# A change to a kernel

A Trainium2 kernel in Tile for eight cores. Each change is traced through the code before it is run; then its result is given, and at the end why.

## The inputs

From the reference program:

~~~python
kernel_name = 'mk_adaln_d1_jaxref_r8_ad37ce'
~~~

The reference program's inputs, by name, type and shape, before any split over the cores:

~~~text
L0_attn_hidden_states: bfloat16 [1, 1024, 512]
L0_attn_W_in: bfloat16 [2048, 512]
L0_attn_conv_w: bfloat16 [1024, 4]
L0_attn_conv_b: bfloat16 [1024]
L0_attn_Wx: bfloat16 [64, 1024]
L0_attn_dt_ln_w: bfloat16 [32]
L0_attn_b_ln_w: bfloat16 [16]
L0_attn_c_ln_w: bfloat16 [16]
L0_attn_Wdt: bfloat16 [1024, 32]
L0_attn_dt_bias: bfloat16 [1024]
L0_attn_A: bfloat16 [1024, 16]
L0_attn_D_param: bfloat16 [1024]
L0_attn_W_out: bfloat16 [512, 1024]
L0_ffn_weight: bfloat16 [512, 512]
L0_ffn_lora_A: bfloat16 [8, 512, 16]
L0_ffn_lora_B: bfloat16 [8, 16, 512]
L0_ffn_gw1: bfloat16 [32, 512]
L0_ffn_gb1: bfloat16 [32]
L0_ffn_ln_gamma: bfloat16 [32]
L0_ffn_ln_beta: bfloat16 [32]
L0_ffn_gw2: bfloat16 [8, 32]
L0_ffn_gb2: bfloat16 [8]
L0_c: bfloat16 [1, 512]
L0_wmod: bfloat16 [512, 3072]
~~~

## The kernel

This version passes the check below.

~~~python
import concourse.bass as bass
import concourse.tile as tile
from concourse import mybir
from concourse.libnrt import get_dma_mask_from_physical, logical_to_physical_core_id
from concourse.replica_groups import CoreAddress
BF = mybir.dt.bfloat16
H = mybir.dt.float16
F32 = mybir.dt.float32
U32 = mybir.dt.uint32
ALU = mybir.AluOpType
ACTF = mybir.ActivationFunctionType
AX = mybir.AxisListType
ALL8 = ("core_a", "core_b", "hbm")
def input_shard_spec():
    return {
        "L0_attn_hidden_states": (None, ALL8, None),
        "L0_wmod": (None, ALL8),
        "L0_attn_conv_w": (ALL8, None),
        "L0_attn_conv_b": (ALL8,),
        "L0_attn_Wdt": (ALL8, None),
        "L0_attn_dt_bias": (ALL8,),
        "L0_attn_A": (ALL8, None),
        "L0_attn_D_param": (ALL8,),
        "L0_attn_W_out": (None, ALL8),
        "L0_attn_Wx": (None, ALL8),
        "L0_ffn_weight": ("hbm", ("core_a", "core_b")),
    }
NB = 16
LAST = 15
EVB = (6, 9, 12, 15)
US = (0, 1, 4, 7, 10, 13)
EC_DVE = (6, 9, 12, 15)
TAPS = (((1, -2), (0, -1), (1, -1), (0, 0)), ((0, -1), (1, -1), (0, 0), (1, 0)))
def kernel(tc, ins, outs):
    nc = tc.nc
    out = outs[0]
    x_d = ins["L0_attn_hidden_states"][0, :, :]
    win = ins["L0_attn_W_in"]
    V, S, G, T, SP = nc.vector, nc.scalar, nc.gpsimd, nc.tensor, nc.sync
    pn_d = nc.dram_tensor("pn_d", [32, 2, 8, 64], H)
    with (
        tc.sbuf_pool(name="sb", bufs=1) as sb,
        tc.sbuf_pool(name="ring", bufs=3) as ring,
        tc.psum_pool(name="ps", bufs=1) as ps,
    ):
        def t(name, shape, dt=BF, pool=sb, **k):
            return pool.tile(shape, dt, name=name, **k)
        ps_a = tc.psum_pool(name="psa", bufs=1)
        mmp = [ps_a.__enter__()]
        def mm(name, shape, dt=F32):
            return mmp[0].tile(shape, dt, name=name, tag="mm", bufs=4)
        def tp(name, shape, dt):
            return mmp[0].tile(shape, dt, name=name, tag="tp", bufs=2)
        def warm(n, cols=512):
            p = mm("warm", [128, 512])
            for _ in range(n):
                T.matmul(p[:, 0:cols], lhsT=ones[:, 0:128], rhs=ones[:, 0:cols], start=True, stop=True)
        modall = t("modall", [128, 8, 3], F32)
        hA_all = t("hA_all", [128, 8, 2, 128], H)
        hB_all = t("hB_all", [128, 8, 128], H)
        hC_all = t("hC_all", [128, 8, 128], H)
        u_all = t("u_all", [128, 8, 128], H)
        dt_all = t("dt_all", [32, 8, 128], H)
        bc_all = t("bc_all", [32, 8, 128], H)
        dB_all = t("dB_all", [128, 8, 320], H)
        dB2_all = t("dB2_all", [128, 8, 256], H)
        dB3_all = [t(f"dB3_all{i}", [128, 8, 256], H) for i in range(3)]
        dC_all = [t(f"dC_all{i}", [128, 8, 3, 128], H) for i in range(2)]
        y_all = t("y_all", [128, 8, 128], H)
        woT = t("woT", [128, 8, 512], H)
        wf_all = t("wf_all", [128, 8, 256], H)
        wx_all = t("wx_all", [128, 8, 64], H)
        cnt_all = t("cnt_all", [128, 8, 2], F32)
        out_all = t("out_all", [128, 8, 512])
        cc_cm = tc.collective(
            replica_groups=[list(range(8))],
            shared_outs=[modall[:], hA_all[:], hB_all[:], hC_all[:], u_all[:], dt_all[:], bc_all[:], dB_all[:], dB2_all[:], *[d_[:] for d_ in dB3_all + dC_all], pn_d[:, :, :, :], y_all[:], cnt_all[:], out_all[:], woT[:], wf_all[:], wx_all[:]],
            sems=22,
        )
        cc = cc_cm.__enter__()
        s_mod, s_ha, s_hb, s_hc, s_u, s_dt, s_db, s_db2, s_db3, s_db4, s_db5, s_dc, s_dc2, s_pd, s_y, s_c, s_near, s_f1, s_f2, s_wo, s_bc, s_wx = cc.sems
        def bcast(dst, src, sem, pat="R p f -> S p R f", a2a=False):
            inc = cc.remote_dma_broadcast_einops(dst, src, remote_sem=sem, **({"rearrange": pat} if a2a else {"repeat": pat}))
            cc.wait_inc(sem, inc, acquire=[dst])
        ms = tc.manual_schedule()
        ms.__enter__()
        bc = lambda ap, n: ap.unsqueeze(0).broadcast_to([128, n])
        cT = t("cT", [128, 4])
        S.dma_start(out=cT[:], in_=ins["L0_c"][:, :].rearrange("o (k p) -> p (o k)", p=128))
        x_sb = t("x_sb", [128, 512])
        SP.dma_start(out=x_sb[:], in_=x_d[:, :])
        wm = t("wm", [128, 4, 384])
        SP.dma_start(out=wm[:], in_=ins["L0_wmod"][:, :].rearrange("(k p) j -> p k j", p=128))
        pid = SP.partition_id()
        wi = t("wi", [128, 2, 512])
        wsrc = win[:, :].rearrange("(g c) h -> c g h", g=2)
        SP.dma_start(out=wi[:], in_=wsrc[bass.ds(pid * 128, 128), :, :])
        cw = t("cw", [128, 5])
        SP.dma_start(out=cw[:, 0:4], in_=ins["L0_attn_conv_w"][:, :])
        SP.dma_start(out=cw[:, 4:5], in_=ins["L0_attn_conv_b"][:].unsqueeze(1))
        wx = t("wx", [64, 128])
        SP.dma_start(out=wx[:], in_=ins["L0_attn_Wx"][:, :])
        wdt = t("wdt", [128, 32])
        SP.dma_start(out=wdt[:], in_=ins["L0_attn_Wdt"][:, :])
        gw1 = t("gw1", [32, 512])
        SP.dma_start(out=gw1[:], in_=ins["L0_ffn_gw1"][:, :])
        par = t("par", [128, 18])
        SP.dma_start(out=par[:, 0:16], in_=ins["L0_attn_A"][:, :])
        SP.dma_start(out=par[:, 16:17], in_=ins["L0_attn_dt_bias"][:].unsqueeze(1))
        SP.dma_start(out=par[:, 17:18], in_=ins["L0_attn_D_param"][:].unsqueeze(1))
        lnw = t("lnw", [128, 64])
        SP.dma_start(out=lnw[:, 0:32], in_=bc(ins["L0_attn_dt_ln_w"][:], 32))
        SP.dma_start(out=lnw[:, 32:48], in_=bc(ins["L0_attn_b_ln_w"][:], 16))
        SP.dma_start(out=lnw[:, 48:64], in_=bc(ins["L0_attn_c_ln_w"][:], 16))
        rp = t("rp", [128, 104])
        SP.dma_start(out=rp[:, 0:32], in_=bc(ins["L0_ffn_gb1"][:], 32))
        SP.dma_start(out=rp[:, 32:64], in_=bc(ins["L0_ffn_ln_gamma"][:], 32))
        SP.dma_start(out=rp[:, 64:96], in_=bc(ins["L0_ffn_ln_beta"][:], 32))
        SP.dma_start(out=rp[:, 96:104], in_=bc(ins["L0_ffn_gb2"][:], 8))
        gwb = t("gwb", [128, 256])
        SP.dma_start(out=gwb[:], in_=bc(ins["L0_ffn_gw2"][:, :].rearrange("e j -> (e j)"), 256))
        wo = t("wo", [128, 4, 128])
        SP.dma_start(out=wo[:], in_=ins["L0_attn_W_out"][:, :].rearrange("(k p) d -> p k d", p=128))
        wf = t("wf", [128, 2, 128])
        SP.dma_start(out=wf[:], in_=ins["L0_ffn_weight"][:, :].rearrange("(k p) d -> p k d", p=128))
        lb = t("lb", [128, 512])
        SP.dma_start(out=lb[:], in_=ins["L0_ffn_lora_B"][:, :, :].rearrange("e r o -> (e r) o"))
        ident = t("ident", [128, 128])
        G.memset(ident[:], 1.0)
        G.affine_select(out=ident[:], in_=ident[:], compare_op=ALU.is_equal, fill=0.0, base=0, pattern=[[-1, 128]], channel_multiplier=1)
        sel0 = t("sel0", [32, 128], H)
        G.memset(sel0[:], 1.0)
        G.affine_select(out=sel0[:], in_=sel0[:], compare_op=ALU.is_equal, fill=0.0, base=0, pattern=[[0, 128]], channel_multiplier=1)
        ones = t("ones", [128, 512], H)
        V.memset(ones[:], 1.0)
        nhalf = t("nhalf", [128, 4], F32)
        V.memset(nhalf[:], -0.5)
        u_raw = t("u_raw", [128, 2, 514], H)
        V.memset(u_raw[:, :, 0:2], 0.0)
        hPs = [t(f"hP{i}", [128, 514], H) for i in range(4)]
        for h_ in hPs:
            V.memset(h_[:, 0:1], 0.0)
        wxm = t("wxm", [128, 64], H)
        p_sb = t("p_sb", [128, 67], F32)
        V.memset(p_sb[:, 32:33], (32 * 1e-6) ** 0.5)
        V.memset(p_sb[:, 49:50], (16 * 1e-6) ** 0.5)
        V.memset(p_sb[:, 66:67], (16 * 1e-6) ** 0.5)
        hid = t("hid", [128, 33], F32)
        V.memset(hid[:, 32:33], (32 * 1e-5) ** 0.5)
        warm(7)
        cs1 = t("cs1", [128, 4], F32)
        S.activation(cs1[:], cT[:], ACTF.Silu)
        st = t("sta", [128, 6], F32)
        V.bn_stats(out=st[:], in_=x_sb[:])
        csil = t("csil", [128, 4, 2])
        V.tensor_copy(csil[:, :, 0], cs1[:])
        mva = t("mva", [128, 2], F32)
        V.bn_aggr(out=mva[:], in_=st[:])
        V.tensor_tensor(out=csil[:, :, 1], in0=cs1[:], in1=csil[:, :, 0], op=ALU.subtract)
        vea = t("vea", [128, 1], F32)
        V.tensor_scalar_add(vea[:], mva[:, 1:2], 1e-5)
        idh = t("idh", [128, 128], H)
        V.tensor_copy(idh[:], ident[:])
        id64 = t("id64", [128, 64], H)
        rsa = t("rsa", [128, 1], F32)
        G.tensor_tensor(out=rsa[:], in0=vea[:], in1=nhalf[:, 0:1], op=ALU.pow)
        pm = mm("pm", [128, 3, 2])
        for j in range(3):
            for k in range(4):
                T.matmul(pm[:, j, :], lhsT=wm[:, k, j * 128:(j + 1) * 128], rhs=csil[:, k, :], start=(k == 0), stop=(k == 3))
        warm(1, 256)
        xn = t("xn", [128, 512], H)
        pTs = [mm("pT", [128, 2, 128], H) for _ in range(2)]
        xTs = [t(f"xT{i}", [128, 2, 128], H) for i in range(2)]
        for i in range(2):
            V.tensor_scalar(out=xn[:, i * 256:i * 256 + 256], in0=x_sb[:, i * 256:i * 256 + 256], scalar1=mva[:, 0:1], scalar2=rsa[:], op0=ALU.subtract, op1=ALU.mult)
            for k in range(2):
                T.transpose(pTs[i][:, k, :], xn[:, (2 * i + k) * 128:(2 * i + k + 1) * 128], idh[:])
        x_out = lambda i: xTs[i][:].rearrange("c k (p j) -> c k j p", p=2)
        x_in = lambda i: pTs[i][:].rearrange("c k (j p) -> c k j p", p=2)
        S.copy(x_out(0), x_in(0))
        msb = t("msb", [128, 3], F32)
        V.tensor_reduce(out=msb[:], in_=pm[:], axis=AX.X, op=ALU.add)
        V.tensor_copy(x_out(1), x_in(1))
        bcast(modall[:], msb[:], s_mod)
        bcast(hA_all[:], xTs[0][:], s_ha, "R p k f -> S p R k f")
        bcast(hB_all[:], xTs[1][:, 0, :], s_hb)
        bcast(hC_all[:], xTs[1][:, 1, :], s_hc)
        gbo = t("gbo", [128, 2], F32)
        mod = modall[:].rearrange("p r j -> p (r j)")
        pws = [tp("pw_", [128, 2, 2, 128], BF) for _ in range(2)]
        for k in range(4):
            for g in range(2):
                T.transpose(pws[k // 2][:, k % 2, g, :], wi[:, g, k * 128:(k + 1) * 128], ident[:])
        wTs = [t(f"wT{i}", [128, 2, 2, 128], H) for i in range(2)]
        V.tensor_copy(wTs[0][:], pws[0][:])
        S.copy(wTs[1][:], pws[1][:])
        pwx = mm("pwx", [128, 64], BF)
        T.transpose(pwx[:], wx[:], ident[0:64, 0:64])
        S.copy(wxm[:], pwx[:])
        bcast(wx_all[:], wxm[:], s_wx)
        cwf = t("cwf", [128, 5], F32)
        G.tensor_copy(cwf[:], cw[:])
        dg = t("dg", [128, 4, 128], H)
        bd = lambda dst, ident_, src, k, w: G.tensor_tensor(out=dst, in0=ident_.unsqueeze(1).broadcast_to([128, k, w]), in1=src.unsqueeze(2).broadcast_to([128, k, w]), op=ALU.mult)
        bd(dg[:], idh[:], cwf[:, 0:4], 4, 128)
        cap1 = t("cap1", [128, 4], F32)
        V.tensor_scalar_add(cap1[:], mod[:, 4:8], 1.0)
        sav = t("sav", [128, 4], H)
        V.tensor_copy(sav[:], mod[:, 0:4])
        wS = t("wS", [128, 4, 2, 128], H)
        for k in range(4):
            V.tensor_scalar_mul(wS[:, k, :, :], wTs[k // 2][:, k % 2, :, :], cap1[:, k:k + 1])
        pwd = mm("pwd", [32, 128], BF)
        T.transpose(pwd[:], wdt[:], ident[:])
        ptg = tp("ptg", [128, 4, 32], BF)
        for k in range(4):
            T.transpose(ptg[:, k, :], gw1[:, k * 128:(k + 1) * 128], ident[0:32, 0:32])
        warm(1)
        psb = mm("psb", [128, 2])
        for g in range(2):
            for k in range(4):
                T.matmul(psb[:, g:g + 1], lhsT=wTs[k // 2][:, k % 2, g, :], rhs=sav[:, k:k + 1], start=(k == 0), stop=(k == 3))
        warm(1, 256)
        bsb = t("bsb", [128, 2], F32)
        V.tensor_copy(bsb[:], psb[:])
        wdtT = t("wdtT", [32, 128], H)
        V.tensor_copy(wdtT[:], pwd[:])
        gT = t("gT", [128, 4, 32], F32)
        gmean = t("gmean", [128, 4], F32)
        gTc = t("gTc", [128, 4, 32], F32)
        Wr = t("Wr", [128, 4, 32], H)
        Wrc = t("Wrc", [128, 4, 32], H)
        bv = t("bv", [128, 32], F32)
        V.tensor_copy(gT[:], ptg[:])
        V.tensor_reduce(out=gmean[:], in_=gT[:], axis=AX.X, op=ALU.add)
        V.scalar_tensor_tensor(out=gTc[:], in0=gmean[:].unsqueeze(2).broadcast_to([128, 4, 32]), scalar=-1.0 / 32, in1=gT[:], op0=ALU.mult, op1=ALU.add)
        gm = t("gm", [128, 2, 4], F32)
        sg = t("sg", [128, 2, 4], F32)
        gag = t("gag", [128, 2, 4], F32)
        cbp1 = t("cbp1", [128, 4], F32)
        gv = mod.rearrange("p (b w c) -> p b w c", b=2, w=3)[:, :, 2, :]
        G.tensor_scalar(out=sg[:], in0=gv, scalar1=0.0, scalar2=2.0, op0=ALU.is_ge, op1=ALU.mult)
        G.tensor_scalar(out=sg[:], in0=sg[:], scalar1=-1.0, scalar2=None, op0=ALU.add)
        G.tensor_tensor(out=gm[:], in0=gv, in1=sg[:], op=ALU.mult)
        G.tensor_scalar(out=gm[:], in0=gm[:], scalar1=0.25, scalar2=None, op0=ALU.max)
        G.tensor_tensor(out=gag[:], in0=sg[:], in1=gm[:], op=ALU.mult)
        G.tensor_scalar(out=cbp1[:], in0=mod[:, 16:20], scalar1=1.0, scalar2=None, op0=ALU.add)
        cv2 = t("cv2", [128, 4, 4], H)
        cv2v = cv2[:].rearrange("p k (a b) -> p k a b", a=2)
        G.tensor_scalar(out=cv2v[:, :, 0, :], in0=cbp1[:].unsqueeze(2).broadcast_to([128, 4, 2]), scalar1=-1.0, scalar2=None, op0=ALU.mult)
        G.tensor_copy(cv2v[:, :, 1, :], mod[:, 12:16].unsqueeze(2).broadcast_to([128, 4, 2]))
        gTh = t("gTh", [128, 4, 32], H)
        G.tensor_copy(gTh[:], gTc[:])
        idpc = t("idpc", [128, 128], H)
        G.tensor_copy(idpc[:].rearrange("t (j p) -> t j p", p=2), idh[:].rearrange("t (p j) -> t j p", p=2))
        idtc = t("idtc", [128, 128], H)
        G.tensor_copy(idtc[:].rearrange("t (p j) -> t p j", p=2), idh[:].rearrange("t (j p) -> t p j", p=2))
        G.tensor_tensor(out=id64[:], in0=idh[:, 0:64], in1=idh[:, 64:128], op=ALU.add)
        SP.dma_start(out=gbo[:], in_=gag[:, 1, bass.ds((pid % 2) * 2, 2)])
        dga = t("dga", [128, 4, 128], H)
        dgb = t("dgb", [128, 4, 128], H)
        dgo = t("dgo", [128, 2, 128], H)
        for k in range(4):
            G.tensor_scalar(out=dga[:, k, :], in0=idh[:], scalar1=gag[:, 0, k:k + 1], scalar2=0.125, op0=ALU.mult, op1=ALU.mult)
        bd(dgb[:], idh[:], gag[:, 1, :], 4, 128)
        def proj(p, g, hf, ks):
            for k in ks:
                src = hA_all[:, :, k, :] if k < 2 else (hB_all, hC_all)[k - 2][:]
                T.matmul(p[:], lhsT=wS[:, k, g, :], rhs=src[:, hf * 4:hf * 4 + 4, :].rearrange("c r (p j) -> c p r j", p=2), start=(k == 0), stop=(k == 3))
        pus = [mm("pu", [128, 2, 4, 64]) for _ in range(2)]
        proj(pus[0], 0, 0, (0, 1))
        proj(pus[1], 0, 1, (0, 1))
        proj(pus[0], 0, 0, (2,))
        proj(pus[1], 0, 1, (2,))
        proj(pus[0], 0, 0, (3,))
        proj(pus[1], 0, 1, (3,))
        S.activation(u_raw[:, :, 2:258], pus[0][:].rearrange("d p r j -> d p (r j)"), ACTF.Identity, bias=bsb[:, 0:1])
        V.tensor_scalar(out=u_raw[:, :, 258:514], in0=pus[1][:].rearrange("d p r j -> d p (r j)"), scalar1=bsb[:, 0:1], scalar2=None, op0=ALU.add)
        u = t("u", [128, 8, 128], H)
        for hf in range(2):
            cv = mm("cv", [128, 2, 256])
            for p in range(2):
                for k, (q, sh) in enumerate(TAPS[p]):
                    lo = 2 + sh + 256 * hf
                    T.matmul(cv[:, p, :], lhsT=dg[:, k, :], rhs=u_raw[:, q, lo:lo + 256], start=(k == 0), stop=(k == 3))
            S.activation(u[:, hf * 4:hf * 4 + 4, :].rearrange("d r (p j) -> d p r j", p=2), cv[:].rearrange("d p (r j) -> d p r j", j=64), ACTF.Silu, bias=cwf[:, 4:5])
        bcast(u_all[:], u[:], s_u, "R p S f -> S p R f", a2a=True)
        rpf = t("rpf", [128, 104], F32)
        G.tensor_copy(rpf[:], rp[:])
        ids = t("ids", [128, 128])
        G.tensor_scalar(out=ids[:], in0=ident[:], scalar1=1.0 / 256, scalar2=None, op0=ALU.mult)
        msk = t("msk", [128, 8], F32)
        G.memset(msk[:], 1.0)
        G.affine_select(out=msk[:], in_=msk[:], compare_op=ALU.is_ge, fill=0.0, base=0, pattern=[[-16, 8]], channel_multiplier=1)
        G.affine_select(out=msk[:], in_=msk[:], compare_op=ALU.is_ge, fill=0.0, base=15, pattern=[[16, 8]], channel_multiplier=-1)
        iot = t("iot", [128, 2, 8], U32)
        G.iota(iot[:], pattern=[[0, 2], [1, 8]], base=0, channel_multiplier=0, allow_small_or_imprecise_dtypes=True)
        bd(dgo[:], idh[:], gbo[:], 2, 128)
        V.tensor_tensor(out=Wr[:], in0=gTc[:], in1=cbp1[:].unsqueeze(2).broadcast_to([128, 4, 32]), op=ALU.mult)
        parf = t("parf", [128, 18], F32)
        V.tensor_copy(parf[:], par[:])
        dgD = t("dgD", [128, 128], H)
        V.tensor_scalar_mul(dgD[:], idh[:], parf[:, 17:18])
        gbm = t("gbm", [128, 1], F32)
        gbn = t("gbn", [128, 32], F32)
        gs = t("gs", [128, 2, 512], H)
        for hf in range(2):
            pg = mm("pg", [128, 2, 4, 64])
            proj(pg, 1, hf, range(4))
            S.activation(gs[:, :, hf * 256:hf * 256 + 256], pg[:].rearrange("d p r j -> d p (r j)"), ACTF.Silu, bias=bsb[:, 1:2])
        pwo = mm("pwo", [128, 512])
        for k in range(4):
            T.matmul(pwo[:, k * 128:(k + 1) * 128], lhsT=wo[:, k, :], rhs=dga[:, k, :], start=True, stop=True)
        wom = t("wom", [128, 512], H)
        S.copy(wom[:], pwo[:])
        pp = mm("pp", [128, 64])
        for b in range(8):
            T.matmul(pp[:], lhsT=u_all[:, b, :], rhs=wx_all[:, b, :], start=(b == 0), stop=(b == 7))
        pgb = mm("pgb", [128, 512])
        for k in range(4):
            T.matmul(pgb[:, k * 128:(k + 1) * 128], lhsT=ones[:, 0:128], rhs=dgb[:, k, :], start=True, stop=True)
        SEG = ((0, 32, 0), (33, 49, 32), (50, 66, 48))
        V.tensor_copy(p_sb[:, 0:32], pp[:, 0:32])
        s3 = t("s3", [128, 3], F32)
        r3 = t("r3", [128, 3], F32)
        junk = t("junk", [128, 67], F32)
        pn = t("pn", [128, 64], H)
        def sumsq(i):
            a, b, _ = SEG[i]
            V.scalar_tensor_tensor(out=junk[:, a:b + 1], in0=p_sb[:, a:b + 1], scalar=1.0 / (b - a), in1=p_sb[:, a:b + 1], op0=ALU.mult, op1=ALU.mult, accum_out=s3[:, i:i + 1])
        def scale(i):
            a, b, o = SEG[i]
            V.scalar_tensor_tensor(out=pn[:, o:o + b - a], in0=p_sb[:, a:b], scalar=r3[:, i:i + 1], in1=lnw[:, o:o + b - a], op0=ALU.mult, op1=ALU.mult)
        sumsq(0)
        G.tensor_tensor(out=r3[:, 0:1], in0=s3[:, 0:1], in1=nhalf[:, 0:1], op=ALU.pow)
        V.tensor_copy(p_sb[:, 33:67].rearrange("p (a b) -> p a b", a=2)[:, :, 0:16], pp[:, 32:64].rearrange("p (a b) -> p a b", a=2))
        sumsq(1)
        sumsq(2)
        sp0 = t("sp0", [128, 1], F32)
        S.activation(sp0[:], nhalf[:, 0:1], ACTF.Softplus)
        pgs = t("pgs", [128, 512], H)
        S.activation(pgs[:], pgb[:], ACTF.Copy, scale=1.0 / 16)
        G.tensor_tensor(out=r3[:, 1:3], in0=s3[:, 1:3], in1=nhalf[:, 0:2], op=ALU.pow)
        scale(0)
        ppd = tp("ppd", [32, 128], H)
        T.transpose(ppd[:], pn[:, 0:32], idh[:])
        dtT = t("dtT", [32, 128], H)
        V.tensor_copy(dtT[:], ppd[:])
        bcast(dt_all[:], dtT[:], s_dt)
        scale(1)
        scale(2)
        ppb = tp("ppb", [32, 128], H)
        T.transpose(ppb[:], pn[:, 32:64], idh[:])
        pS = mm("pS", [128, 64])
        for k in range(4):
            T.matmul(pS[:, 0:32], lhsT=ones[:, 0:128], rhs=Wr[:, k, :], start=(k == 0), stop=(k == 3))
        for k in range(4):
            T.matmul(pS[:, 32:64], lhsT=cv2[:, k, 2:3].broadcast_to([128, 128]), rhs=gTh[:, k, :], start=(k == 0), stop=(k == 3))
        bcT = t("bcT", [32, 128], H)
        V.tensor_copy(bcT[:], ppb[:])
        bcast(bc_all[:], bcT[:], s_bc)
        BG = t("BG", [128, 16], F32)
        jg = t("jg", [128, 5, 2], F32)
        p3 = lambda lo: pn[:, lo + 1:lo + 16].rearrange("p (a b) -> p a b", b=3)[:, :, 1:3]
        V.tensor_copy(BG[:, 1:16], pn[:, 33:48])
        V.scalar_tensor_tensor(out=jg[:], in0=p3(32), scalar=1.0, in1=p3(48), op0=ALU.mult, op1=ALU.mult, accum_out=BG[:, 0:1])
        dB = t("dB", [128, 320], H)
        dB2 = t("dB2", [128, 4, 256], H)
        CG = t("CG", [128, 6], F32)
        idp = idh[:].rearrange("t (p j) -> t j p", p=2)
        V.tensor_tensor(out=dB[:, 192:320].rearrange("t (n j) -> t n j", n=2), in0=id64[:].unsqueeze(1).broadcast_to([128, 2, 64]), in1=BG[:, 2:4].unsqueeze(2).broadcast_to([128, 2, 64]), op=ALU.mult)
        V.tensor_scalar_mul(dB[:, 0:64], id64[:], BG[:, 0:1])
        V.tensor_scalar_mul(dB[:, 64:192].rearrange("t (j p) -> t j p", p=2), idp, BG[:, 1:2])
        pCt = tp("pCt", [128, 16], F32)
        T.matmul(pCt[:], lhsT=idpc[:], rhs=pn[:, 48:64], start=True, stop=True)
        bcast(dB_all[:], dB[:], s_db)
        bcast(pn_d[:, :, :, :], bcT[:].rearrange("n (p j) -> n p j", p=2), s_pd, "R n p j -> S n p R j")
        BG3 = BG[:, 4:16].rearrange("p (a b) -> p a b", b=3)
        dC = t("dC", [128, 6, 128], H)
        def build_b(lo, hi):
            k = hi - lo
            bd(dB2[:, lo:hi, 0:128], idpc[:], BG3[:, lo:hi, 0], k, 128)
            G.tensor_tensor(out=dB2[:, lo:hi, 128:256].rearrange("t a (b j) -> t a b j", b=2), in0=id64[:].unsqueeze(1).unsqueeze(1).broadcast_to([128, k, 2, 64]), in1=BG3[:, lo:hi, 1:3].unsqueeze(3).broadcast_to([128, k, 2, 64]), op=ALU.mult)
        build_b(0, 1)
        bcast(dB2_all[:], dB2[:, 0, :], s_db2)
        def send_b(i):
            bcast(dB3_all[i][:], dB2[:, 1 + i, :], (s_db3, s_db4, s_db5)[i])
        def send_c(i):
            bcast(dC_all[i][:], dC[:, 3 * i:3 * i + 3, :], (s_dc, s_dc2)[i], "R p n f -> S p R n f")
        V.tensor_reduce(out=gbm[:], in_=rpf[:, 0:32], axis=AX.X, op=ALU.add)
        V.scalar_tensor_tensor(out=gbn[:], in0=gbm[:].broadcast_to([128, 32]), scalar=-1.0 / 32, in1=rpf[:, 0:32], op0=ALU.mult, op1=ALU.add)
        V.scalar_tensor_tensor(out=Wrc[:], in0=pS[:, 0:32].unsqueeze(1).broadcast_to([128, 4, 32]), scalar=-1.0 / 512, in1=Wr[:], op0=ALU.mult, op1=ALU.add)
        V.tensor_tensor(out=bv[:], in0=pS[:, 32:64], in1=gbn[:], op=ALU.add)
        V.tensor_copy(CG[:, 0:1], pCt[:, 0:1])
        V.tensor_copy(CG[:, 1:6], pCt[:, 1:16].rearrange("p (a b) -> p a b", b=3)[:, :, 0])
        lbs = t("lbs", [128, 512], H)
        dtv = dt_all[:].rearrange("k r (p j) -> k p r j", p=2)
        bcv = bc_all[:].rearrange("k r (p j) -> k p r j", p=2)
        pwf = mm("pwf", [128, 256])
        for k in range(2):
            T.matmul(pwf[:, k * 128:(k + 1) * 128], lhsT=wf[:, k, :], rhs=dgo[:, k, :], start=True, stop=True)
        wfm = t("wfm", [128, 256], H)
        S.copy(wfm[:], pwf[:])
        pds = [mm("pd", [128, 8, 64]) for _ in range(2)]
        for p in (1, 0):
            T.matmul(pds[p][:], lhsT=wdtT[:], rhs=dtv[:, p, :, :], start=True, stop=True)
        pb0 = [mm("pb0", [128, 8, 64]) for _ in range(2)]
        for p in range(2):
            T.matmul(pb0[p][:], lhsT=sel0[:], rhs=bcv[:, p, :, :], start=True, stop=True)
        delta = t("delta", [128, 2, 512], F32)
        delta2 = t("delta2", [128, 512], F32)
        du = t("du", [128, 8, 128], H)
        par64 = lambda tile_, p: tile_[:, :, p * 64:p * 64 + 64]
        v64 = lambda ap: ap.rearrange("d (r j) -> d r j", j=64)
        for p in (1, 0):
            S.activation(delta[:, p, :], pds[p][:].rearrange("d r j -> d (r j)"), ACTF.Softplus, bias=parf[:, 16:17])
            V.tensor_tensor(out=par64(du, p), in0=v64(delta[:, p, :]), in1=par64(u, p), op=ALU.mult)
        G.tensor_tensor(out=delta2[:], in0=delta[:, 0, :], in1=delta[:, 1, :], op=ALU.add)
        build_b(1, 4)
        bd(dC[:], idtc[:], CG[:], 6, 128)
        pnf = pn_d[:, :, :, :].rearrange("q p r j -> q (p r j)")
        Cs = {}
        la = t("la", [128, 4, 8, 16])
        for n in [n for n in range(NB) if n not in US]:
            if n == 11:
                for k in range(4):
                    SP.dma_start(out=la[:, k, :, :], in_=ins["L0_ffn_lora_A"][:, k * 128:(k + 1) * 128, :].rearrange("e p r -> p e r"))
            d_ = t("Cb", [128, 1024], H, ring, tag="Cb", bufs=6)
            SP.dma_start(out=d_[:], in_=pnf[16 + n, :].unsqueeze(0).broadcast_to([128, 1024]))
            Cs[n] = d_[:].rearrange("d (p f) -> d p f", p=2)
        ae, a2, bE, bO, m1s, hcs, hO = {}, {}, {}, {}, {}, {}, {}
        pys = [ps.tile([128, 512], F32, name=f"py{i}", tag=f"y{i}", bufs=1) for i in range(2)]
        for p in range(2):
            T.matmul(v64(pys[p][:]), lhsT=dgD[:], rhs=par64(u, p), start=True, stop=False, skip_group_check=True)
        pdT = tp("pdT", [128, 8, 128], H)
        for r in range(8):
            T.transpose(pdT[:, r, :], du[:, r, :], idh[:])
        ps_a.__exit__(None, None, None)
        ps_b = tc.psum_pool(name="psb", bufs=1)
        psb_ = ps_b.__enter__()
        def exps(n, parts):
            sc = parf[:, n:n + 1]
            for c in parts:
                if c == "u":
                    ae[n] = t("au", [128, 512, 2], F32, ring, tag="au", bufs=2)
                    S.activation(ae[n][:].rearrange("d k p -> d p k"), delta[:], ACTF.Exp, scale=sc)
                elif c == "e":
                    ae[n] = t("ae", [128, 2, 512], H, ring, tag="ae", bufs=5)
                    S.activation(ae[n][:], delta[:], ACTF.Exp, scale=sc)
                else:
                    a2[n] = t("a2", [128, 512], F32, ring, tag="a2", bufs=4)
                    S.activation(a2[n][:], delta2[:], ACTF.Exp, scale=sc)
        def diag(n, p, r):
            sl = slice(p * 64, p * 64 + 64)
            if n < 4:
                o = 192 + (n - 2) * 64 if n else 0
                return dB_all[sl, r, o:o + 64]
            o = 128 + ((n - 1) % 3 - 1) * 64
            return dB2_all[sl, r, o:o + 64] if n < 7 else dB3_all[(n - 7) // 3][sl, r, o:o + 64]
        def pb(n, dst, p, stop):
            for r in range(8):
                T.matmul(dst[:, r, :], lhsT=duT[p * 64:p * 64 + 64, r, :], rhs=diag(n, p, r), start=(stop or r == 0), stop=stop, skip_group_check=True)
        def pbU(n):
            bO[n] = psb_.tile([128, 8, 128], F32, name="bU", tag="bu", bufs=1)
            for r in range(8):
                d_ = dB_all[:, r, 64:192] if n == 1 else dB2_all[:, r, 0:128] if n == 4 else dB3_all[(n - 7) // 3][:, r, 0:128]
                T.matmul(bO[n][:, r, :], lhsT=duT[:, r, :], rhs=d_, start=True, stop=True, skip_group_check=True)
        def pbE(n):
            bE[n] = psb_.tile([128, 8, 64], F32, name="bE", tag="pt" if n == 3 else "be", bufs=1)
            pb(n, bE[n], 0, True)
        def pbO(n):
            bO[n] = psb_.tile([128, 8, 64], F32, name="bO", tag="bo", bufs=2)
            pb(n, bO[n], 1, False)
        def evac_b(n):
            bEs = t("bEs", [128, 512], H, ring, tag="bEs", bufs=2)
            S.copy(bEs[:], bE[n][:].rearrange("d r j -> d (r j)"))
            bE[n] = bEs[:].rearrange("d (r j) -> d r j", j=64)
        def m1(n):
            m1s[n] = t("m1", [128, 512], H, ring, tag="m1", bufs=3)
            V.tensor_tensor(out=m1s[n][:], in0=ae[n][:, 1, :], in1=bE[n].rearrange("d r j -> d (r j)") if n in EVB else bE[n][:].rearrange("d r j -> d (r j)"), op=ALU.mult)
        def addm(n):
            T.matmul(bO[n][:].rearrange("d r j -> d (r j)"), lhsT=idh[:], rhs=m1s[n][:], start=False, stop=True, skip_group_check=True)
        def ec(n):
            (V if n in EC_DVE else G).tensor_tensor(out=Cs[n][:, 0, :], in0=Cs[n][:, 0, :], in1=ae[n][:, 0, :], op=ALU.mult)
        def scanU(n, lo=0, hi=512):
            if lo == 0:
                hO[n] = t("hU", [128, 512, 2], H, ring, tag="hU", bufs=3)
            tv = lambda ap: ap[:, lo:hi, :].rearrange("d k p -> d (k p)")
            src = b0[:] if n == 0 else bO[n][:].rearrange("d r (j p) -> d (r j) p", p=2)
            V.tensor_tensor_scan(out=tv(hO[n][:]), data0=tv(ae[n][:]), data1=tv(src), initial=0.0 if lo == 0 else hO[n][:, lo - 1, 1:2], op0=ALU.mult, op1=ALU.add)
        def scanP(n, lo=0, hi=512):
            hO[n] = hPs[n % 4]
            h_ = hO[n]
            src = bO[n][:].rearrange("d r j -> d (r j)")
            V.tensor_tensor_scan(out=h_[:, 1 + lo:1 + hi], data0=a2[n][:, lo:hi], data1=src[:, lo:hi], initial=0.0 if lo == 0 else h_[:, lo:lo + 1], op0=ALU.mult, op1=ALU.add)
        def cmul(n, eng, p, lo=0, hi=512):
            if n not in hcs:
                hcs[n] = t("hc", [128, 2, 512], H, ring, tag="hc", bufs=4)
            eng.tensor_tensor(out=hcs[n][:, p, lo:hi], in0=hO[n][:, p + lo:p + hi], in1=Cs[n][:, p, lo:hi], op=ALU.mult)
        def acc(n, ps_=(0, 1)):
            for p in ps_:
                T.matmul(pys[p][:], lhsT=idh[:], rhs=hcs[n][:, p, :], start=False, stop=(n == LAST), skip_group_check=True)
        def transU(n):
            pht = psb_.tile([128, 8, 128], H, name="pht", tag="pt", bufs=1)
            for r in range(8):
                T.transpose(pht[:, r, :], hO[n][:, r * 64:r * 64 + 64, :].rearrange("d j p -> d (j p)"), idh[:])
            hcs[n] = t("hcT", [128, 8, 128], H, ring, tag="hcT", bufs=4)
            return pht
        def evacU(n, pht):
            S.copy(hcs[n][:], pht[:])
        def accU(n):
            for p in range(2):
                for r in range(8):
                    T.matmul(pys[p][:, r * 64:r * 64 + 64], lhsT=hcs[n][:, r, :], rhs=dC_all[US.index(n) // 3][:, r, US.index(n) % 3, p * 64:p * 64 + 64], start=False, stop=False, skip_group_check=True)
        duT = t("duT", [128, 8, 128], H)
        b0 = t("b0", [128, 512, 2], H)
        for p in (1, 0):
            V.tensor_tensor(out=v64(b0[:, :, p]), in0=pb0[p][:], in1=par64(du, p), op=ALU.mult)
        ae[0] = t("au", [128, 512, 2], F32, ring, tag="au", bufs=2)
        for hf in range(2):
            c = slice(hf * 256, hf * 256 + 256)
            S.activation(ae[0][:, c, :].rearrange("d k p -> d p k"), delta[:, :, c], ACTF.Exp, scale=parf[:, 0:1])
        S.copy(duT[:], pdT[:])
        exps(1, "u")
        exps(2, "e")
        exps(3, "e")
        exps(2, "2")
        exps(3, "2")
        exps(5, "e")
        exps(4, "u")
        scanU(0, 0, 256)
        scanU(0, 256, 512)
        ec(2)
        ec(3)
        G.tensor_tensor(out=lbs[:], in0=pgs[:], in1=lb[:], op=ALU.mult)
        pbU(1)
        pbE(2)
        pbE(3)
        for r in range(8):
            T.matmul(pys[0][:, r * 64:r * 64 + 64], lhsT=duT[0:64, r, :], rhs=diag(0, 0, r), start=False, stop=False, skip_group_check=True)
        pbO(2)
        pbO(3)
        scanU(1)
        m1(2)
        addm(2)
        pht = transU(0)
        m1(3)
        addm(3)
        evacU(0, pht)
        pbU(4)
        pbE(5)
        exps(6, "e")
        pht = transU(1)
        evacU(1, pht)
        scanP(2)
        scanP(3)
        cmul(2, G, 0)
        cmul(2, G, 1)
        ec(5)
        cmul(3, G, 0)
        cmul(3, G, 1)
        send_b(0)
        send_c(0)
        for u in US[2:]:
            a, b = u + 1, u + 2
            more = u + 3 < NB
            m1(a)
            pbO(a)
            addm(a)
            scanU(u)
            pbE(b)
            if b in EVB:
                evac_b(b)
            exps(a, "2")
            exps(b, "2")
            pbO(b)
            if not more:
                accU(7)
                accU(10)
                acc(u - 2)
            m1(b)
            addm(b)
            pht = transU(u)
            if more:
                exps(u + 4, "e")
            evacU(u, pht)
            if more:
                exps(u + 3, "u")
                exps(u + 5, "e")
            if b in EC_DVE:
                ec(b)
            scanP(a)
            if more:
                pbU(u + 3)
                scanP(b)
                cmul(a, G, 0)
                cmul(a, G, 1)
                ec(u + 4)
                cmul(b, G, 0)
                cmul(b, G, 1)
                pbE(u + 4)
                for m in {7: (0, 1), 10: (4,)}.get(u, ()):
                    accU(m)
                acc(u - 2)
                acc(u - 1)
            else:
                acc(u - 1)
                accU(u)
                cmul(a, G, 1)
                scanP(b)
                cmul(a, V, 0)
                cmul(b, V, 1)
                cmul(b, V, 0)
            if u == 4:
                send_b(1)
                send_c(1)
            if u == 7:
                send_b(2)
                inc = cc.remote_dma_broadcast_einops(woT[:], wom[:], remote_sem=s_wo, repeat="R p f -> S p R f")
                inc += cc.remote_dma_broadcast_einops(wf_all[:], wfm[:], remote_sem=s_wo, repeat="R p f -> S p R f")
                cc.wait_inc(s_wo, inc, acquire=[woT[:], wf_all[:]])
        augW = t("augW", [4, 512], H)
        augA = t("augA", [4, 128], H)
        acc(14)
        acc(LAST, (1, 0))
        ps_b.__exit__(None, None, None)
        ps_c = tc.psum_pool(name="psc", bufs=1)
        mmp[0] = ps_c.__enter__()
        yg = t("yg", [128, 8, 128], H)
        for p in (1, 0):
            V.scalar_tensor_tensor(out=yg[:].rearrange("d r (j p) -> d r j p", p=2)[:, :, :, p], in0=v64(pys[p][:]), scalar=1.0 / 32, in1=v64(gs[:, p, :]), op0=ALU.mult, op1=ALU.mult)
        bcast(y_all[:], yg[:], s_y, "R p S f -> S p R f", a2a=True)
        paw = mm("paw", [4, 512])
        for k in range(4):
            T.matmul(paw[:], lhsT=cv2[:, k, :], rhs=wf_all[:, 2 * k:2 * k + 2, :], start=(k == 0), stop=(k == 3))
        S.copy(augW[:], paw[:])
        paa = mm("paa", [4, 128])
        for k in range(4):
            T.matmul(paa[:], lhsT=cv2[:, k, :], rhs=la[:, k, :, :].rearrange("p e r -> p (e r)"), start=(k == 0), stop=(k == 3))
        S.copy(augA[:], paa[:])
        warm(3)
        XC = ((0, 256), (256, 384), (384, 512))
        pxs = [ps.tile([128, 256], F32, name=f"px{i}", tag=f"y{i}", bufs=1) for i in range(2)] + [mm("px2", [128, 128])]
        px = [pxs[0][:], pxs[1][:, 0:128], pxs[2][:]]
        for i, (lo, hi) in enumerate(XC):
            T.matmul(px[i], lhsT=ids[:], rhs=x_sb[:, lo:hi], start=True, stop=False, skip_group_check=True)
        x2h = t("x2h", [128, 512], H)
        x2T = [t(f"x2T{i}", [128, 2, 128], H) for i in range(2)]
        stb = t("stb", [128, 3, 6], F32)
        pxt = []
        for i, (lo, hi) in enumerate(XC):
            for b in range(8):
                T.matmul(px[i], lhsT=y_all[:, b, :], rhs=woT[:, b, lo:hi], start=False, stop=(b == 7), skip_group_check=True)
        S.copy(x2h[:, 0:256], px[0])
        V.bn_stats(out=stb[:, 0, :], in_=px[0])
        pxt.append(tp("pxt", [128, 2, 128], H))
        for kk in range(2):
            T.transpose(pxt[0][:, kk, :], x2h[:, kk * 128:(kk + 1) * 128], idh[:])
        S.copy(x2h[:, 256:384], px[1])
        V.bn_stats(out=stb[:, 1, :], in_=px[1])
        V.bn_stats(out=stb[:, 2, :], in_=px[2])
        S.copy(x2h[:, 384:512], px[2])
        S.copy(x2T[0][:], pxt[0][:])
        pxt.append(tp("pxt", [128, 2, 128], H))
        for kk in range(2):
            T.transpose(pxt[1][:, kk, :], x2h[:, 256 + kk * 128:384 + kk * 128], idh[:])
        S.copy(x2T[1][:], pxt[1][:])
        ph = mm("ph", [128, 32])
        warm(1)
        for k in range(4):
            T.matmul(ph[:], lhsT=x2T[k // 2][:, k % 2, :], rhs=Wrc[:, k, :], start=(k == 0), stop=(k == 3))
        xp = t("xp", [128, 4, 128], H)
        for k in range(4):
            S.activation(xp[:, k, :], x2T[k // 2][:, k % 2, :], ACTF.Copy, scale=cbp1[:, k:k + 1])
        x2f = t("x2f", [128, 256], F32)
        S.activation(x2f[:], px[0], ACTF.Copy, scale=256.0)
        pzs = [ps.tile([128, 256], F32, name=f"pz{i}", tag=f"y{i}", bufs=1) for i in range(2)]
        def main(i):
            for k in range(4):
                T.matmul(pzs[i][:], lhsT=xp[:, k, :], rhs=wf_all[:, 2 * k + i, :], start=(k == 0), stop=False, skip_group_check=True)
        main(1)
        ptm = mm("ptm", [128, 128])
        for k in range(4):
            T.matmul(ptm[:], lhsT=la[:, k, :, :].rearrange("p e r -> p (e r)"), rhs=xp[:, k, :], start=(k == 0), stop=False)
        main(0)
        warm(2)
        mvb = t("mvb", [128, 2], F32)
        V.bn_aggr(out=mvb[:], in_=stb[:])
        rs2 = t("rs2", [128, 1], F32)
        veb = t("veb", [128, 1], F32)
        V.tensor_scalar_add(veb[:], mvb[:, 1:2], 1e-5 / 65536)
        G.tensor_tensor(out=rs2[:], in0=veb[:], in1=nhalf[:, 0:1], op=ALU.pow)
        V.scalar_tensor_tensor(out=hid[:, 0:32], in0=ph[:], scalar=rs2[:], in1=bv[:], op0=ALU.mult, op1=ALU.add)
        hsq = t("hsq", [128, 33], F32)
        hs = t("hs", [128, 1], F32)
        V.scalar_tensor_tensor(out=hsq[:], in0=hid[:], scalar=1.0 / 32, in1=hid[:], op0=ALU.mult, op1=ALU.mult, accum_out=hs[:])
        rsr = t("rsr", [128, 1], F32)
        G.tensor_tensor(out=rsr[:], in0=hs[:], in1=nhalf[:, 0:1], op=ALU.pow)
        hg = t("hg", [128, 32], F32)
        V.tensor_tensor(out=hg[:], in0=hid[:, 0:32], in1=rpf[:, 32:64], op=ALU.mult)
        st2 = t("st2", [128, 4], H)
        sd = t("sd", [128, 1], F32)
        V.tensor_tensor(out=sd[:], in0=veb[:], in1=rs2[:], op=ALU.mult)
        V.tensor_copy(st2[:, 0:1], mvb[:, 0:1])
        V.scalar_tensor_tensor(out=hid[:, 0:32], in0=hg[:], scalar=rsr[:], in1=rpf[:, 64:96], op0=ALU.mult, op1=ALU.add)
        prod = t("prod", [128, 8, 32], F32)
        V.scalar_tensor_tensor(out=prod[:], in0=hid[:, 0:32].unsqueeze(1).broadcast_to([128, 8, 32]), scalar=0.0, in1=gwb[:].rearrange("p (e j) -> p e j", e=8), op0=ALU.max, op1=ALU.mult)
        V.tensor_copy(st2[:, 2:3], sd[:])
        V.tensor_tensor(out=st2[:, 1:2], in0=mvb[:, 0:1], in1=st2[:, 0:1], op=ALU.subtract)
        gates = t("gates", [128, 8], F32)
        V.tensor_reduce(out=gates[:], in_=prod[:], axis=AX.X, op=ALU.add)
        V.tensor_tensor(out=st2[:, 3:4], in0=sd[:], in1=st2[:, 2:3], op=ALU.subtract)
        pst2 = tp("pst2", [4, 128], H)
        T.transpose(pst2[:], st2[:], idh[:])
        warm(1)
        stT2 = t("stT2", [4, 128], H)
        S.copy(stT2[:], pst2[:])
        dgs = t("dgs", [128, 128], H)
        V.tensor_scalar(out=dgs[:], in0=idh[:], scalar1=sd[:], scalar2=256.0, op0=ALU.mult, op1=ALU.mult)
        T.matmul(ptm[:], lhsT=augA[:], rhs=stT2[:], start=False, stop=True)
        T.matmul(pzs[1][:], lhsT=stT2[:], rhs=augW[:, 256:512], start=False, stop=False, skip_group_check=True)
        tm = t("tm", [128, 128], H)
        S.copy(tm[:], ptm[:])
        V.tensor_tensor(out=gates[:], in0=gates[:], in1=rpf[:, 96:104], op=ALU.add)
        mx = t("mx", [128, 8], F32)
        V.max(out=mx[:], in_=gates[:])
        ix = t("ix", [128, 8], U32)
        V.max_index(out=ix[:], in_max=mx[:], in_values=gates[:])
        e2 = t("e2", [128, 1], F32)
        S.activation(e2[:], mx[:, 0:1], ACTF.Exp, scale=-1.0, bias=mx[:, 1:2])
        oh = t("oh", [128, 2, 8], H)
        pc = mm("pc", [128, 16])
        V.tensor_tensor(out=oh[:], in0=iot[:], in1=ix[:, 0:2].unsqueeze(2).broadcast_to([128, 2, 8]), op=ALU.is_equal)
        T.matmul(pc[:], lhsT=ones[:, 0:128], rhs=oh[:], start=True, stop=True)
        T.matmul(pzs[1][:], lhsT=dgs[:], rhs=x2h[:, 256:512], start=False, stop=False, skip_group_check=True)
        T.matmul(pzs[0][:], lhsT=stT2[:], rhs=augW[:, 0:256], start=False, stop=False, skip_group_check=True)
        cnt = t("cnt", [128, 2], F32)
        jc = t("jc", [128, 2, 8], F32)
        for k in range(2):
            V.scalar_tensor_tensor(out=jc[:, k, :], in0=pc[:, k * 8:k * 8 + 8], scalar=1.0, in1=msk[:], op0=ALU.mult, op1=ALU.mult, accum_out=cnt[:, k:k + 1])
        bcast(cnt_all[:], cnt[:], s_c, "R p k -> S p R k")
        g2 = t("g2", [128, 2], F32)
        V.tensor_scalar_add(g2[:, 1:2], e2[:], 1.0)
        V.reciprocal(out=g2[:, 0:1], in_=g2[:, 1:2])
        V.tensor_tensor(out=g2[:, 1:2], in0=g2[:, 0:1], in1=e2[:], op=ALU.mult)
        wk = t("wk", [128, 2, 8, 16], H)
        pw = tp("pw", [128, 2, 128], H)
        for k in range(2):
            V.tensor_scalar_mul(wk[:, k, :, :], oh[:, k, :].unsqueeze(2).broadcast_to([128, 8, 16]), g2[:, k:k + 1])
            T.transpose(pw[:, k, :], wk[:, k, :, :].rearrange("p e r -> p (e r)"), idh[:])
        warm(2)
        tk = t("tk", [128, 2, 128], H)
        for k in range(2):
            V.tensor_tensor(out=tk[:, k, :], in0=tm[:], in1=pw[:, k, :], op=ALU.mult)
        csum = t("csum", [128, 2], F32)
        V.tensor_reduce(out=csum[:], in_=cnt_all[:].rearrange("p r k -> p k r"), axis=AX.X, op=ALU.add)
        alw = t("alw", [128, 2], F32)
        V.tensor_scalar(out=alw[:], in0=csum[:], scalar1=384.0, scalar2=None, op0=ALU.is_le)
        tT = [t(f"tT{i}", [128, 128], H) for i in range(2)]
        V.tensor_scalar_mul(tT[0][:], tk[:, 0, :], alw[:, 0:1])
        V.scalar_tensor_tensor(out=tT[1][:], in0=tk[:, 1, :], scalar=alw[:, 1:2], in1=tT[0][:], op0=ALU.mult, op1=ALU.add)
        of = t("of", [128, 512])
        for i in range(2):
            T.matmul(pzs[i][:], lhsT=tT[1][:], rhs=lbs[:, i * 256:i * 256 + 256], start=False, stop=True, skip_group_check=True)
        V.scalar_tensor_tensor(out=of[:, 0:256], in0=pzs[0][:], scalar=rs2[:], in1=x2f[:], op0=ALU.mult, op1=ALU.add)
        S.activation(of[:, 256:512], pzs[1][:], ACTF.Copy, scale=rs2[:])
        orow = out[0, :, :].rearrange("(r p) f -> p r f", p=128)
        def route(src, dst):
            a = logical_to_physical_core_id(src)
            b = logical_to_physical_core_id(dst)
            return CoreAddress.from_physical(b), get_dma_mask_from_physical(a, b)
        ms.__exit__(None, None, None)
        P, E = mybir.EngineType.Pool, mybir.EngineType.SP
        for arm in tc.SwitchCoreId([P, E], n=128):
            rank = arm.logical % 8
            base = arm.logical - rank
            cnts = [route(base + q, base)[1].bit_count() for q in range(8)]
            if rank:
                peer, mask = route(arm.logical, base)
                kw = dict(pid=peer.pnc, routing_id=peer.rid, dma_engine_mask=mask)
                if rank < 4:
                    cc.remote_dma(out_all[:, rank, :], of[:], remote_sem=s_near, **kw)
                else:
                    cc.remote_dma(out_all[0:64, rank, :], of[0:64, :], remote_sem=s_f1, **kw)
                    cc.remote_dma(out_all[64:128, rank, :], of[64:128, :], remote_sem=s_f2, **kw)
            else:
                SP.dma_start(out=orow[:, 0, :], in_=of[:])
                cc.wait_inc(s_near, sum(cnts[1:4]), acquire=[out_all[:, 1:4, :]])
                SP.dma_start(out=orow[:, 1:4, :], in_=out_all[:, 1:4, :])
                cc.wait_inc(s_f1, sum(cnts[4:8]), acquire=[out_all[0:64, 4:8, :]])
                SP.dma_start(out=orow[0:64, 4:8, :], in_=out_all[0:64, 4:8, :])
                cc.wait_inc(s_f2, sum(cnts[4:8]), acquire=[out_all[64:128, 4:8, :]])
                SP.dma_start(out=orow[64:128, 4:8, :], in_=out_all[64:128, 4:8, :])
        ps_c.__exit__(None, None, None)
        cc_cm.__exit__(None, None, None)
~~~

## The check

Each version is built for the chip and then run in the instruction-level simulator with its race detector on. The run must end, and the outputs must be finite and agree with the reference within bounds. A version can fail by a data race, a semaphore race, a deadlock, NaN or inf, wrong values, a read of memory that it has not written, or a refusal by the build. The simulator fills memory that was never written with NaN and refuses most reads of bytes that still belong to an earlier tile. Tile gives a tile its slot at its first write; tiles of one tag take their slots in the order in which the code first writes them, while other ready work may be reordered; a deadlock over slots is found when the kernel is built. The race detector takes semaphore waits and drains, with what follows from them, as order. Queue order serves between TensorE's matmuls and transposes, except in the row-tile case below; on another engine it does not order a compute instruction's write after an earlier compute instruction's read, whatever the distance. It also counts as data races, when nothing orders them, two engines on one PSUM bank and 32-partition quadrant, reads included; two matmuls from different row tiles of one tiling mode into one bank and quadrant; and two Pool instructions in which different Q7 cores both read or both write the same 16 partitions, the cores being counted from each operand's start partition. A wait on an engine's compute instruction covers its earlier compute instructions. Most reads of SBUF or PSUM bytes last written under another tensor's name are refused, padding included.

## Change 1, to the kernel above

~~~diff
--- before.py
+++ after.py
@@ -157,13 +157,11 @@
         mva = t("mva", [128, 2], F32)
         V.bn_aggr(out=mva[:], in_=st[:])
         V.tensor_tensor(out=csil[:, :, 1], in0=cs1[:], in1=csil[:, :, 0], op=ALU.subtract)
-        vea = t("vea", [128, 1], F32)
-        V.tensor_scalar_add(vea[:], mva[:, 1:2], 1e-5)
         idh = t("idh", [128, 128], H)
         V.tensor_copy(idh[:], ident[:])
         id64 = t("id64", [128, 64], H)
         rsa = t("rsa", [128, 1], F32)
-        G.tensor_tensor(out=rsa[:], in0=vea[:], in1=nhalf[:, 0:1], op=ALU.pow)
+        G.tensor_scalar(out=rsa[:], in0=mva[:, 1:2], scalar1=1e-5, scalar2=-0.5, op0=ALU.add, op1=ALU.pow)
         pm = mm("pm", [128, 3, 2])
         for j in range(3):
             for k in range(4):
@@ -660,7 +658,7 @@
         S.copy(x2h[:, 256:384], px[1])
         V.bn_stats(out=stb[:, 1, :], in_=px[1])
         V.bn_stats(out=stb[:, 2, :], in_=px[2])
-        S.copy(x2h[:, 384:512], px[2])
+        V.tensor_copy(x2h[:, 384:512], px[2])
         S.copy(x2T[0][:], pxt[0][:])
         pxt.append(tp("pxt", [128, 2, 128], H))
         for kk in range(2):
@@ -689,8 +687,8 @@
         V.bn_aggr(out=mvb[:], in_=stb[:])
         rs2 = t("rs2", [128, 1], F32)
         veb = t("veb", [128, 1], F32)
+        G.tensor_scalar(out=rs2[:], in0=mvb[:, 1:2], scalar1=1e-5 / 65536, scalar2=-0.5, op0=ALU.add, op1=ALU.pow)
         V.tensor_scalar_add(veb[:], mvb[:, 1:2], 1e-5 / 65536)
-        G.tensor_tensor(out=rs2[:], in0=veb[:], in1=nhalf[:, 0:1], op=ALU.pow)
         V.scalar_tensor_tensor(out=hid[:, 0:32], in0=ph[:], scalar=rs2[:], in1=bv[:], op0=ALU.mult, op1=ALU.add)
         hsq = t("hsq", [128, 33], F32)
         hs = t("hs", [128, 1], F32)
@@ -755,14 +753,13 @@
             V.tensor_tensor(out=tk[:, k, :], in0=tm[:], in1=pw[:, k, :], op=ALU.mult)
         csum = t("csum", [128, 2], F32)
         V.tensor_reduce(out=csum[:], in_=cnt_all[:].rearrange("p r k -> p k r"), axis=AX.X, op=ALU.add)
-        alw = t("alw", [128, 2], F32)
-        V.tensor_scalar(out=alw[:], in0=csum[:], scalar1=384.0, scalar2=None, op0=ALU.is_le)
         tT = [t(f"tT{i}", [128, 128], H) for i in range(2)]
-        V.tensor_scalar_mul(tT[0][:], tk[:, 0, :], alw[:, 0:1])
-        V.scalar_tensor_tensor(out=tT[1][:], in0=tk[:, 1, :], scalar=alw[:, 1:2], in1=tT[0][:], op0=ALU.mult, op1=ALU.add)
+        for k in range(2):
+            V.scalar_tensor_tensor(out=tT[k][:], in0=csum[:, k:k + 1].broadcast_to([128, 128]), scalar=384.0, in1=tk[:, k, :], op0=ALU.is_le, op1=ALU.mult)
         of = t("of", [128, 512])
-        for i in range(2):
-            T.matmul(pzs[i][:], lhsT=tT[1][:], rhs=lbs[:, i * 256:i * 256 + 256], start=False, stop=True, skip_group_check=True)
+        for k in range(2):
+            for i in range(2):
+                T.matmul(pzs[i][:], lhsT=tT[k][:], rhs=lbs[:, i * 256:i * 256 + 256], start=False, stop=(k == 1), skip_group_check=True)
         V.scalar_tensor_tensor(out=of[:, 0:256], in0=pzs[0][:], scalar=rs2[:], in1=x2f[:], op0=ALU.mult, op1=ALU.add)
         S.activation(of[:, 256:512], pzs[1][:], ACTF.Copy, scale=rs2[:])
         orow = out[0, :, :].rearrange("(r p) f -> p r f", p=128)
~~~

### Trace

1. The diff in order.
 - Hunk 1 drops `vea` and its V add. `rsa` now comes from one `G.tensor_scalar` on `mva[:, 1:2]` with immediates 1e-5 and -0.5.
 - Hunk 2 moves the copy of `px[2]` (PSUM, tag "mm") into `x2h[:, 384:512]` from S to V.
 - Hunk 3 computes `rs2` by `G.tensor_scalar` on `mvb[:, 1:2]`, ahead of the V write of `veb`.
 - Hunk 4 drops `alw`. `tT[0]` and `tT[1]` become two independent gated products, and the `lbs` matmuls go from two to four on `pzs[0]`, `pzs[1]` (tags y0, y1).

2. Hunk 1, names. Is `vea` read anywhere else? Its only reader was the removed `G.tensor_tensor`. `rsa` is still written before `V.tensor_scalar(... scalar2=rsa[:] ...)` on `xn`. `nhalf` keeps its memset and its other readers (the `r3` and `rsr` pows and the Softplus input). No name is left dangling.

3. Hunk 1, legality and value. Both operands are [128,1] F32 in SBUF, so GpSimd touches no PSUM. The two-immediate form already runs on G at `sg` (is_ge then mult), and pow already runs on G in the `r3` line. With op0 add and op1 pow the result is (var + 1e-5)^(-0.5): var is nonnegative, so the base is at least 1e-5 and the result at most about 316. Operand order is in0 op scalar, so the exponent is -0.5 and not the base. No NaN or inf arises.

4. Hunk 1, order. G now depends on `V.bn_aggr(out=mva[:])` rather than on the add. Tile records that read-after-write per tile and emits the wait. Did the old wait on `vea` cover some other V write that G needs later? It covered the `nhalf` memset, whose next G reader is `r3`. That read carries its own tracked dependency, and its `s3` input comes from a far later V instruction. `idh` was written after `vea`, so the old wait never covered it; `bd(dg[:], idh[:], ...)` depends on it directly. V reads `rsa` across engines with its own dependency. `mva` is written once, so its two readers, G and V, cannot clash over it. Closed.

5. Hunk 2, bank question: can V and another engine meet on the bank of `px[2]`? `px[2]` is `pxs[2]`, one "mm" tile of [128,128] F32, 512 bytes in its own bank. Its accessors are T (one `ids` matmul and eight `y_all` matmuls), `V.bn_stats(stb[:, 2, :])` and now `V.tensor_copy`. After the last matmul both readers sit on V, so the former S and V pair on that bank is gone. Meanwhile S reads `px[1]`, which lies in the y1 bank: a different bank. The pair on `px[1]` (S copy, V `bn_stats`) is untouched, and same-bank pairs of two engines within a tensor are serialized by Tile.

6. Hunk 2, destination: `x2h` columns 256:384 are written by S and 384:512 by V, disjoint bytes 512..767 and 768..1023 per partition. The readers of 384:512 are the second `T.transpose` into `pxt[1]` (kk=1 gives 384:512) and the later matmul with `rhs=x2h[:, 256:512]`. Both follow in code and take a wait on V. PSUM is only read, and the F32 to fp16 cast goes to SBUF, which V may do.

7. Hunk 2, cycle question: could V stall on T while T waits on V? V's sequence is `bn_stats` 0, 1, 2, then the copy, each needing from T only the `px` matmuls, which T issues before any `pxt` transpose. T then waits for the copy. The tag "mm" in `ps_c` has four slots: `paw`, `paa`, `warm`, `px2`, then `ph` takes the slot of `paw`, the next `warm` that of `paa`, `ptm` that of the first `warm`. The following `warm(2)` may need the slot of `px2`, released by V instructions that wait on nothing later. No loop forms.

8. Hunk 3: `rs2` reads `mvb` after `V.bn_aggr(out=mvb[:])`. `veb` is still written by V from the same `mvb` and is read in `sd` on V. G and V both only read `mvb[:, 1:2]`. The removed edge is from `veb` to G; the kept edges are from `rs2` to V in `hid`, `sd` and `of[:, 0:256]`, and to S in `of[:, 256:512]`. The base is at least 1e-5/65536, about 1.5e-10, so `rs2` is at most about 8e4 in F32, as before. `sd = veb * rs2` keeps its identity. The `pow` operands start at partition 0, so each Q7 core works on its own 16 partitions.

9. Hunk 4, the products. For k=0: in0 is `csum[:, 0:1].broadcast_to([128, 128])`, scalar 384.0, is_le gives 1.0 or 0.0, then mult by `tk[:, 0, :]`. For k=1 the same with column 1. The old `tT[0]` was `tk0 * alw0`, so that one is unchanged. The old `tT[1]` was the sum; now it is only `tk1 * alw1`. Is the broadcast legal? `gbm[:].broadcast_to([128, 32])` is the same F32 step-0 in0 form on the same instruction, and both inputs lie in SBUF from partition 0, one quadrant. Mixed dtypes F32 and fp16 are converted on load.

10. Hunk 4, the matmuls by hand. (k=0,i=0): `pzs[0]` += tT0ᵀ·lbs[:, 0:256], stop False. (0,1): `pzs[1]` with 256:512, stop False. (1,0) and (1,1): tT1, stop True. The sum tT0ᵀ·L + tT1ᵀ·L equals (tT0+tT1)ᵀ·L, so the missing addition on V is done in PSUM.

11. Do the written bits hold? `main(i)` opens each tile with start=(k == 0) over [128,256] in its own bank (tags y0, y1), setting bits on all those columns. No later start=True lands in those banks: `ptm`, `pst2`, `pc`, `pw` and `warm` are in other tiles, and live tiles hold different banks. The Trainium skill (PSUM) says that a matmul without `first_mm` adds where the bit is set, so all four accumulate. Queue order serves between TensorE writes, and all four use the full 128 rows.

12. Readers: `V.scalar_tensor_tensor(out=of[:, 0:256], in0=pzs[0][:])` and `S.activation(of[:, 256:512], pzs[1][:])` come after all four matmuls in code. They sit in two banks. The last writer of `pzs[0]` is (1,0), so V may read y0 while T writes y1: different banks, no conflict. `tT[0]` and `tT[1]` are separate tiles, each written by V before its T read. `csum` was fully written by the `tensor_reduce`, after the acquire on `cnt_all`. `alw` has no other reader.

13. Weighing. Every changed value is algebraically the same, apart from fp16 rounding of the sum, which becomes F32 accumulation. The riskiest new access is the split accumulation into `pzs`, closed by the start=True in `main(i)`. What remains is a builder objection to the add/pow pair on Pool, for which no printed line speaks. The forecast is a pass.

Verdict before the run: it passes the check (chance of passing: 91 in 100).

### Result

The version was refused by the build.

~~~text
AssertionError: tensor_scalar on nc.gpsimd: op0=add and op1=pow must each be one of bypass, add, subtract, mult, max, min, is_equal, is_gt, is_ge, is_le, is_lt, the Pool engine's TENSOR_SCALAR op set (neuron-cc: NCC_IXCG966 "Instruction engine check failed (Pool)"; a bit-vector op pair is a Vector-engine-only form there, NCC_IBIR766). not_equal and the bit-vector ops run on nc.vector.tensor_scalar; divide, pow, mod and abs_max on neither engine's tensor_scalar
~~~

## Why change 1 failed

Another version passed the same check. Against the failing version:

~~~diff
--- before.py
+++ after.py
@@ -27,7 +27,7 @@
     }
 NB = 16
 LAST = 15
-EVB = (6, 9, 12, 15)
+EVB = (15,)
 US = (0, 1, 4, 7, 10, 13)
 EC_DVE = (6, 9, 12, 15)
 TAPS = (((1, -2), (0, -1), (1, -1), (0, 0)), ((0, -1), (1, -1), (0, 0), (1, 0)))
@@ -157,11 +157,13 @@
         mva = t("mva", [128, 2], F32)
         V.bn_aggr(out=mva[:], in_=st[:])
         V.tensor_tensor(out=csil[:, :, 1], in0=cs1[:], in1=csil[:, :, 0], op=ALU.subtract)
+        vea = t("vea", [128, 1], F32)
+        V.tensor_scalar_add(vea[:], mva[:, 1:2], 1e-5)
         idh = t("idh", [128, 128], H)
         V.tensor_copy(idh[:], ident[:])
         id64 = t("id64", [128, 64], H)
         rsa = t("rsa", [128, 1], F32)
-        G.tensor_scalar(out=rsa[:], in0=mva[:, 1:2], scalar1=1e-5, scalar2=-0.5, op0=ALU.add, op1=ALU.pow)
+        G.tensor_tensor(out=rsa[:], in0=vea[:], in1=nhalf[:, 0:1], op=ALU.pow)
         pm = mm("pm", [128, 3, 2])
         for j in range(3):
             for k in range(4):
@@ -551,6 +553,8 @@
         exps(6, "e")
         pht = transU(1)
         evacU(1, pht)
+        exps(5, "2")
+        exps(6, "2")
         scanP(2)
         scanP(3)
         cmul(2, G, 0)
@@ -570,8 +574,6 @@
             pbE(b)
             if b in EVB:
                 evac_b(b)
-            exps(a, "2")
-            exps(b, "2")
             pbO(b)
             if not more:
                 accU(7)
@@ -586,6 +588,8 @@
             if more:
                 exps(u + 3, "u")
                 exps(u + 5, "e")
+                exps(u + 4, "2")
+                exps(u + 5, "2")
             if b in EC_DVE:
                 ec(b)
             scanP(a)
@@ -687,8 +691,8 @@
         V.bn_aggr(out=mvb[:], in_=stb[:])
         rs2 = t("rs2", [128, 1], F32)
         veb = t("veb", [128, 1], F32)
-        G.tensor_scalar(out=rs2[:], in0=mvb[:, 1:2], scalar1=1e-5 / 65536, scalar2=-0.5, op0=ALU.add, op1=ALU.pow)
         V.tensor_scalar_add(veb[:], mvb[:, 1:2], 1e-5 / 65536)
+        G.tensor_tensor(out=rs2[:], in0=veb[:], in1=nhalf[:, 0:1], op=ALU.pow)
         V.scalar_tensor_tensor(out=hid[:, 0:32], in0=ph[:], scalar=rs2[:], in1=bv[:], op0=ALU.mult, op1=ALU.add)
         hsq = t("hsq", [128, 33], F32)
         hs = t("hs", [128, 1], F32)
~~~

The build stops on a rule about which ops an instruction may carry. The message says a `tensor_scalar` on `nc.gpsimd` may use only bypass, add, subtract, mult, max, min, is_equal, is_gt, is_ge, is_le and is_lt, in both op slots; `op0=add` is in that list and `op1=pow` is not. It adds that pow is on neither engine's `tensor_scalar`.

Two changed lines carry that pair: `G.tensor_scalar(out=rsa[:], in0=mva[:, 1:2], scalar1=1e-5, scalar2=-0.5, op0=ALU.add, op1=ALU.pow)` and the `rs2` line with `scalar1=1e-5 / 65536`. The message does not name the tile; the `rsa` line is likely the one met first, since the code issues it first. The `rs2` line breaks the same rule.

In the kernel before the change, pow on Pool stands only in `G.tensor_tensor`, with the exponent read from `nhalf`. Its `G.tensor_scalar` lines use is_ge, mult, add and max, all from the list, never pow.

Hunks 2 and 6 cure it: `G.tensor_tensor` again takes the pow, on `vea` and `veb`, into which `V.tensor_scalar_add` has added epsilon. The other four hunks change `EVB` and move `exps` calls, and touch no Pool `tensor_scalar`. The refused form is gone, not hidden. The rule comes from the message.

On a chip. The build refuses this version, so no program exists and nothing reaches a chip.

The trace in hindsight. Step 3 went wrong. It joined two true facts: "The two-immediate form already runs on G at `sg` (is_ge then mult), and pow already runs on G in the `r3` line." It assumed that an op accepted by one instruction is accepted by another on the same engine. The `r3` line is `G.tensor_tensor(..., op=ALU.pow)`, a different instruction.

The printed code gave a hint, though not the list itself: `nhalf` is a tile of -0.5 built by memset, and every pow before the change reads its exponent from it through `tensor_tensor`, on a base that already holds epsilon.

Step 8 checked the value and partitions of `rs2` but not its op pair. Step 13 did name "a builder objection to the add/pow pair on Pool" and then dismissed it because no printed line spoke. Step 7 puts two tiles in the wrong order: `warm(1)` stands between the `mm("ph", ...)` call and the first matmul into `ph`, so that `warm` tile is first written before `ph` and gets its slot first. This has no effect on the result. The split `pzs` accumulation, closed in steps 10 to 12, stays in the passing version.

To carry over. When a change folds a pow into a Pool `tensor_scalar`, check the op against that instruction's own op set; the same op accepted in `tensor_tensor` on that engine proves nothing for it.
